# A change to a kernel

A Trainium2 kernel in raw Bass. Each change is traced through the code before it is run; then its result is given, and at the end why.

## The inputs

From the reference program:

~~~python
kernel_name = 'mk_prb_d2_jaxref_r8_58c9eb'
~~~

The reference program's inputs, by name, type and shape:

~~~text
L0_attn_hidden_states: float32 [2, 1024, 128]
L0_attn_q_w: float32 [768, 128]
L0_attn_k_w: float32 [768, 128]
L0_attn_v_w: float32 [192, 128]
L0_attn_a_w: float32 [6, 128]
L0_attn_b_w: float32 [6, 128]
L0_attn_g_w: float32 [192, 128]
L0_attn_o_w: float32 [128, 192]
L0_attn_conv_q_w: float32 [768, 4]
L0_attn_conv_k_w: float32 [768, 4]
L0_attn_conv_v_w: float32 [192, 4]
L0_attn_A_log: float32 [6]
L0_attn_dt_bias: float32 [6]
L0_attn_norm_weight: float32 [192]
L0_ffn_Wqkv: float32 [6, 128, 3072]
L0_ffn_q_scale: float32 [6, 64]
L0_ffn_k_scale: float32 [6, 64]
L0_ffn_Wo: float32 [6, 1024, 128]
L0_ffn_ln_g: float32 [6, 128]
L0_ffn_ln_b: float32 [6, 128]
L0_ffn_W1: float32 [6, 128, 682]
L0_ffn_b1: float32 [6, 682]
L0_ffn_W2: float32 [6, 341, 128]
L0_ffn_b2: float32 [6, 128]
L1_attn_Wq: float32 [128, 128]
L1_attn_bq: float32 [128]
L1_attn_Wk: float32 [128, 128]
L1_attn_bk: float32 [128]
L1_attn_Wv: float32 [128, 128]
L1_attn_bv: float32 [128]
L1_attn_Wo: float32 [128, 128]
L1_attn_bo: float32 [128]
L1_ffn_col_emb: float32 [16, 128]
L1_ffn_gate_w1: float32 [128, 64]
L1_ffn_gate_b1: float32 [64]
L1_ffn_gate_w2: float32 [64, 16]
L1_ffn_gate_b2: float32 [16]
L1_ffn_W_cols: float32 [16, 128, 32]
L1_ffn_b_cols: float32 [16, 32]
L1_ffn_proj_w: float32 [512, 128]
L1_ffn_proj_b: float32 [128]
L1_ffn_ln_g: float32 [128]
L1_ffn_ln_b: float32 [128]
~~~

## The kernel

This version passes the check below. Parts that the changes do not touch are left out, as marked.

~~~python
from contextlib import ExitStack
from dataclasses import dataclass
import numpy as np
import concourse.bass as bass
from concourse import mybir
F32 = mybir.dt.float32
BF16 = mybir.dt.bfloat16
I32 = mybir.dt.int32
ALU = mybir.AluOpType
ACT = mybir.ActivationFunctionType
AX = mybir.AxisListType.X
P = 128
BATCH, SEQ, D = 2, 1024, 128
NT = BATCH * SEQ // P
TB = SEQ // P
NEG = -1e30
EXP_MAX = 87.0
def buffers(nc, ctx):
    taken = []
    def sb(name, shape, dt=F32):
        return ctx.enter_context(nc.sbuf_tensor(name, shape, dt))
    def ps(name, shape, dt=F32):
        return ctx.enter_context(nc.psum_tensor(name, shape, dt))
# ... lines 24 to 31 left out
    return sb, ps, sem
# ... lines 33 to 45 left out
        last = eng.tensor_tensor(y, tmp, y, ALU.mult)
# ... lines 47 to 49 left out
def normalise(nc, x, xn, xnT, ident, tag, begin_loads):
    GT = 4
    with ExitStack() as ctx:
        sb, ps, sem = buffers(nc, ctx)
# ... lines 54 to 86 left out
        def _(act):
            for g in range(NT // GT):
                act.wait_ge(tp_done, g + 1)
                act.activation(xnT(GT * g, GT), tp[g % 2][:].rearrange("p t q -> p (t q)"), ACT.Copy).then_inc(xnT_rdy, 1)
            act.wait_ge(xnT_rdy, NT // GT)
def gated_delta(nc, x, xn, ident, identb, dram, load_inputs):
    with ExitStack() as ctx:
        sb, ps, sem = buffers(nc, ctx)
        kqT = sb("kqT", [P, 2, GH, BATCH * SEQ])
        vT = sb("vT", [P, len(VB), BATCH * SEQ])
        gate = sb("gate", [P, NT, VD])
        beta = sb("beta", [P, NT, GH])
        logdecay = sb("logdecay", [P, NT, GH])
# ... lines 100 to 102 left out
        with ExitStack() as first:
# ... lines 104 to 110 left out
            tri = wsb("d_tri", [P, 3, P])
# ... lines 112 to 117 left out
            with nc.Block() as block:
# ... lines 119 to 122 left out
                def _(pool):
                    pool.memset(xnT[:, :, 0:KCONV - 1], 0.0)
                    pool.memset(vT[:], 0.0).then_inc(cleared, 1)
# ... lines 126 to 132 left out
GH, HK, HV, KCONV = 6, 128, 32, 4
KD, VD = GH * HK, GH * HV
VB = [(0, 128), (128, VD - 128)]
NBLK = 2 * GH + len(VB)
LEVELS = 7
FIRST, LAST = 4, LEVELS - 1
# ... lines 139 to 143 left out
AMT = 4
def delta_inputs(nc, ident, xnT, qT, kT, vT, gate, beta, rinv, decay, weights):
    beta, logdecay = beta
    with ExitStack() as ctx:
        sb, ps, sem = buffers(nc, ctx)
        w_qkv, w_abg, w_conv, dt_bias, a_log, tri, w_ld = weights
# ... lines 150 to 164 left out
        sums = norms[1]
# ... lines 166 to 185 left out
        def rows(f):
# ... lines 187 to 195 left out
        def _(pe):
            pe.wait_ge(w_ld, 96)
            pe.wait_ge(init, 1)
            with pe.Fori(0, BATCH) as b:
                for f in range(NBLK):
# ... lines 201 to 209 left out
                    if f >= 2:
# ... lines 211 to 215 left out
                        for c in range(SEQ // 512):
                            mm = pe.matmul(norms[c][0:2 * GH, :], unit[:, 2 * GH - 1 - head:4 * GH - 1 - head],
                                           sqd[f % 2][:, 512 * c:512 * c + 512], start=(head == 0), stop=(head == 2 * GH - 1),
                                           skip_group_check=True)
# ... lines 220 to 238 left out
        def _(act):
# ... lines 240 to 269 left out
            for t in range(NT):
                act.wait_ge(z_done, t + 1)
                act.activation(gate[:, t, :], zp[t % 2][:, 2 * GH:2 * GH + VD], ACT.Silu)
                act.activation(zab[:, t, :], zp[t % 2][:, 0:2 * GH], ACT.Copy).then_inc(z_rdy, 1)
            act.wait_ge(z_rdy, NT)
            act.wait_ge(gate_step, 1)
            act.activation(beta[:], beta[:], ACT.Exp, scale=-1.0).then_inc(act_step, 1)
            act.activation(a_log[:], a_log[:], ACT.Exp).then_inc(act_step, 1)
            act.wait_ge(gate_step, 3)
            act.activation(e1[:], s1[:], ACT.Exp, scale=-1.0).then_inc(act_step, 1)
            act.wait_ge(sums_done, 1)
            act.activation(decay[:].rearrange("p a t h -> p (a t h)"), sums[:, 0:3 * SMALL], ACT.Exp).then_inc(act_step, 1)
            act.wait_ge(act_step, 4)
        @block.vector
        def _(dve):
# ... lines 285 to 314 left out
            def over(row):
                return row[:].rearrange("p (o h) -> p o h", o=1).to_broadcast([P, NT, GH])
# ... lines 317 to 344 left out
def delta_chunks(nc, spare, ident, identb, kqT, vT, gate, beta, logdecay, rinv, decay, dram):
    with ExitStack() as ctx:
        sb, ps, sem = buffers(nc, ctx)
        tri = sb("c_tri", [P, 3, P])
        causal = sb("c_causal", [P, P], BF16)
        blocks = sb("c_blocks", [P, LAST - FIRST, P], BF16)
        gain = sb("c_gain", [P, NT, GH])
        fade = sb("c_fade", [P, NT, GH])
        unnorm = sb("c_unnorm", [P, NT, GH])
        minus = sb("c_minus", [P, NT, GH])
        m1 = sb("c_m1", [P, GH, P])
        gt = sb("c_gt", [P, GH, P])
        amt = [sb(f"c_amt{i}", [P, GH, 2, P]) for i in range(AMT)]
        atm = [sb(f"c_atm{i}", [P, GH, P]) for i in range(LAST - FIRST)]
# ... lines 359 to 367 left out
        state = [sb(f"c_state{i}", [P, GH, HV]) for i in range(BATCH)]
        def carved(at, n, width):
            return spare[:, at:at + n * width].rearrange("p (h v) -> p h v", h=n)
        kn = carved(0, GH, P)
        bv = [carved(GH * P + VD * i, GH, HV) for i in range(2)]
        out = [carved(GH * P + VD * (2 + i), GH, HV) for i in range(2)]
# ... lines 374 to 383 stand in the diff
         u_done, u_rdy, w_done, t_rdy, ttf_rdy, tt_done, tt_rdy, kT_done, kn_rdy, po_done, r_rdy, x_done, x_rdy,
         od_done, s_dec, s_rdy, o_rdy, out_rdy) = (sem("c_" + s) for s in (
            "const_ld small_rdy scaled init cleared m1_rdy v_done bv_rdy gam_done gt_rdy kq_done amt_rdy atm_rdy "
            "ao_done bm_ld bx_step bx_rdy xo_done inv_ld "
            "u_done u_rdy w_done t_rdy ttf_rdy tt_done tt_rdy kT_done kn_rdy po_done r_rdy x_done x_rdy "
            "od_done s_dec s_rdy o_rdy out_rdy").split())
        UNITS = BATCH * TB
        HALF = GH // 2
        PAIRS = GH // 2
        block = ctx.enter_context(nc.Block())
        def has(m):
            return 0 <= m < UNITS
        def place(m):
            return m % BATCH, m % BATCH * TB + m // BATCH
        def tokens(m):
            b, t = place(m)
            return slice(P * t, P * t + P)
        def half(a):
# ... lines 402 to 407 stand in the diff
            return x[..., odd, :]
        def blocked(x, l):
            lead = " ".join("abc"[:len(x.shape) - 1])
            return x.rearrange(f"{lead} (n s) -> {lead} n s", s=1 << l)
        def at_level(m, l, a):
            return 2 * (LAST - FIRST + 1) * m + 2 * (l - FIRST) + a + 1
        def at_turn(m, l, a):
            return 2 * (LAST - FIRST + 1) * m + 2 * (l - FIRST + 1) + a + 1
        def at_change(m, l, a):
            return 2 * (LAST - FIRST) * m + 2 * (l - FIRST) + a + 1
# ... lines 418 to 421 left out
        def per_head(small, m, n):
            t = place(m)[1]
            return small[:, t:t + 1, :].rearrange("p o h -> p h o").to_broadcast([P, GH, n])
        @block.sync
        def _(sp):
            sp.dma_start(tri[:], dram["d_tri"]).then_inc(const_ld, 16)
            sp.dma_start(causal[:], dram["d_causal"]).then_inc(const_ld, 16)
            sp.dma_start(blocks[:], dram["d_blocks"][:, FIRST:LAST, :]).then_inc(const_ld, 16)
            sp.dma_start(eye[:], dram["ident"][0:BLK, 0:BLK].rearrange("(o i) c -> o i c", o=1).broadcast_to([PROBS, BLK, BLK]))\
              .then_inc(const_ld, 16)
# ... lines 432 to 435 left out
            def blocks_in(m):
                sp.wait_ge(amt_rdy, PAIRS * m + PAIRS)
                if m >= 2:
                    sp.wait_ge(bm_ld, 16 * (m - 1))
                sp.dma_start(rows_of(lower_out[m % 2]), amt[m % AMT][:, :, 0, :]).then_inc(ao_done, 16)
# ... lines 441 to 455 left out
            for m in range(UNITS):
                if has(m + 1):
                    blocks_in(m + 1)
                inverses_back(m)
        @block.tensor
# ... lines 461 to 506 stand in the diff
                if l < LAST:
                    pe.wait_ge(atm_rdy, (LAST - FIRST) * m + l - FIRST + 1)
                if l == FIRST:
                    pe.wait_ge(inv_ld, 16 * (m + 1))
# ... lines 511 to 517 stand in the diff
                    else:
                        mm = pe.matmul(bank[P // 2:P, k, :], amt[m % AMT][0:P // 2, h, 0, P // 2:P], inv[m % 2][0:P // 2, h, 0:P // 2],
                                       start=True, stop=True, skip_group_check=True)
                mm.then_inc(u_done, 1)
            def turn_inverse(m, l, a):
                if l < FIRST:
                    pe.wait_ge(inv_ld, 16 * (m + 1))
                else:
                    pe.wait_ge(t_rdy, at_change(m, l, a))
                for k in range(HALF):
                    mm = pe.transpose(heads(t_ps[a])[:, k, :], inv[m % 2][:, HALF * a + k, :], ident[:])
                mm.then_inc(tt_done, 1)
            def left(m, l, a):
                pe.wait_ge(u_rdy, at_level(m, l, a))
                pe.wait_ge(tt_rdy, at_turn(m, l - 1, a))
                if l == FIRST and m >= 1:
                    pe.wait_ge(ttf_rdy, 2 * (m - 1) + a + 1)
                for k in range(HALF):
                    h = HALF * a + k
                    w = heads(w_ps[a], P // 2)
                    if l < LAST:
                        mm = pe.matmul(w[:, k, :], invT[m % 2][:, h, :], u[:, h, :], start=True, stop=True, skip_group_check=True)
                    else:
                        mm = pe.matmul(w[0:P // 2, k, :], u[P // 2:P, h, :], invT[m % 2][P // 2:P, h, P // 2:P], start=True, stop=True,
                                       skip_group_check=True)
                mm.then_inc(w_done, 1)
            def from_state(m, p):
                b = place(m)[0]
                if p == 0 and m >= 1:
                    pe.wait_ge(s_rdy, m)
                    pe.wait_ge(o_rdy, m)
                for h in (2 * p, 2 * p + 1):
                    for a in range(2):
                        mm = pe.matmul(s_ps[:, VD * a + HV * h:VD * a + HV * h + HV], kqT[:, a, h, tokens(m)], state[b][:, h, :],
                                       start=True, stop=True, skip_group_check=True)
                mm.then_inc(po_done, 1)
            def solve(m, a):
                pe.wait_ge(r_rdy, m + 1)
                pe.wait_ge(ttf_rdy, 2 * m + a + 1)
                for h in range(HALF * a, HALF * a + HALF):
                    mm = pe.matmul(s_ps[:, HV * h:HV * h + HV], invT[m % 2][:, h, :], rhs[:, h, :], start=True, stop=True,
                                   skip_group_check=True)
                mm.then_inc(x_done, 1)
            def to_state(m, p):
                pe.wait_ge(x_rdy, m + 1)
                pe.wait_ge(kn_rdy, 2 * m + 2)
                for h in (2 * p, 2 * p + 1):
                    pe.matmul(s_ps[:, VD + HV * h:VD + HV * h + HV], kn[:, h, :], xd[:, h, :], start=True, stop=True, skip_group_check=True)
                    mm = pe.matmul(s_ps[:, HV * h:HV * h + HV], amt[m % AMT][:, h, 1, :], xs[:, h, :], start=True, stop=True,
                                   skip_group_check=True)
                mm.then_inc(od_done, 1)
            pe.wait_ge(const_ld, 64)
            pe.wait_ge(init, 1)
            for s in range(-3, UNITS + 1):
# ... lines 572 to 593 left out
                for a in range(2):
                    if has(s):
                        lower(s, FIRST + 1, a)
                        turn_inverse(s, FIRST, a)
                    if has(s - 1):
                        to_state(s - 1, a)
                for a in range(2):
                    if has(s):
                        left(s, FIRST + 1, a)
# ... lines 603 to 606 left out
                for a in range(2):
                    if has(s):
                        lower(s, LAST, a)
                        turn_inverse(s, FIRST + 1, a)
                for a in range(2):
                    if has(s):
                        left(s, LAST, a)
        @block.scalar
        def _(act):
# ... lines 616 to 622 stand in the diff
                    act.wait_ge(x_done, 2 * (m - 1))
                act.activation(invT[m % 2][:, half(a), :], heads(t_ps[a]), ACT.Copy).then_inc(tt_rdy, 1)
            def keep_keys(m, a):
# ... lines 626 to 637 stand in the diff
                for a in range(2):
                    if has(s):
                        keep_turned(s, FIRST - 1, a)
                if has(s + 3):
                    decay_factors(s + 3, 1)
                for a in range(2):
                    if has(s):
                        keep_lower(s, FIRST, a)
                    if has(s - 1):
                        keep_keys(s - 1, a)
                for l in range(FIRST + 1, LAST + 1):
# ... lines 649 to 653 left out
        def _(dve):
            def residual(m):
                t = place(m)[1]
                po = s_ps[:, 0:2 * VD].rearrange("p (a h v) -> p a h v", a=2, h=GH)
                dve.wait_ge(po_done, PAIRS * m + PAIRS)
                if m >= 2:
                    dve.wait_ge(out_rdy, m - 1)
                dve.tensor_tensor(out[m % 2], po[:, 1], per_head(decay[:, 0], m, HV), ALU.mult)
                if m >= 1:
                    dve.wait_ge(x_done, 2 * m)
                dve.wait_ge(bv_rdy, m + 1)
                for h in range(GH):
                    last = dve.scalar_tensor_tensor(rhs[:, h, :], po[:, 0, h, :], minus[:, t, h:h + 1], bv[m % 2][:, h, :], ALU.mult, ALU.add)
                last.then_inc(r_rdy, 1)
            def solution(m):
                x = heads(s_ps, HV, GH)
                dve.wait_ge(x_done, 2 * m + 2)
                if m >= 1:
                    dve.wait_ge(od_done, PAIRS * m)
                dve.tensor_copy(xs, x)
                dve.tensor_tensor(xd[:], x, per_head(fade, m, HV), ALU.mult).then_inc(x_rdy, 1)
            def advance(m):
                b = place(m)[0]
                dve.wait_ge(od_done, PAIRS * m + PAIRS)
                dve.wait_ge(s_dec, m + 1)
                dve.wait_ge(r_rdy, m + 1)
                dve.tensor_tensor(state[b][:], heads(s_ps, HV, GH, VD), state[b][:], ALU.add).then_inc(s_rdy, 1)
                dve.tensor_tensor(out[m % 2], heads(s_ps, HV, GH), out[m % 2], ALU.add).then_inc(o_rdy, 1)
            def take_values(m):
# ... lines 683 to 689 stand in the diff
                if m >= AMT:
                    dve.wait_ge(od_done, PAIRS * (m - AMT + 1))
                    dve.wait_ge(atm_rdy, (LAST - FIRST) * (m - AMT + 1))
                    dve.wait_ge(ao_done, 16 * (m - AMT + 1))
                    dve.wait_ge(u_done, at_level(m - AMT, LAST, 1))
                t = place(m)[1]
# ... lines 696 to 702 stand in the diff
                dve.wait_ge(w_done, at_level(m, l, a))
                w = heads(w_ps[a], P // 2)
                if l < LAST:
                    part = columns(inv[m % 2][:, half(a), :], l, 0)
                    dve.tensor_tensor(part, part, blocked(w, l), ALU.subtract).then_inc(t_rdy, 1)
                else:
                    part = invT[m % 2][0:P // 2, half(a), P // 2:P]
                    dve.tensor_tensor(part, part, w[0:P // 2], ALU.subtract).then_inc(ttf_rdy, 1)
            r_k = rinv[:, GH:2 * GH, :].rearrange("p h t -> p t h")
            dve.memset(inv[0][:], 0.0).then_inc(cleared, 1)
            dve.tensor_tensor(gain[:], beta[:], r_k, ALU.mult).then_inc(small_rdy, 1)
            for b in range(BATCH):
                last = dve.memset(state[b][:], 0.0)
            last.then_inc(init, 1)
            dve.tensor_scalar(minus[:], decay[:, 0], -1.0, None, ALU.mult)
            dve.reciprocal(unnorm[:], r_k).then_inc(small_rdy, 1)
            dve.wait_ge(small_rdy, 2)
            dve.tensor_tensor(gain[:], gain[:], r_k, ALU.mult).then_inc(small_rdy, 1)
            dve.wait_ge(small_rdy, 3)
            dve.tensor_tensor(fade[:], gain[:], decay[:, 1], ALU.mult).then_inc(small_rdy, 1)
            dve.wait_ge(small_rdy, 4)
            def level(m, l):
                dve.wait_ge(amt_rdy, PAIRS * m + PAIRS)
                if m >= 1:
                    dve.wait_ge(u_done, at_level(m - 1, l, 1))
                mask = blocks[:, l - FIRST, :].rearrange("p (o t) -> p o t", o=1).to_broadcast([P, GH, P])
                dve.tensor_tensor(atm[l - FIRST][:], amt[m % AMT][:, :, 0, :], mask, ALU.mult).then_inc(atm_rdy, 1)
            dve.wait_ge(const_ld, 64)
            for s in range(-3, UNITS + 1):
                for p in range(PAIRS):
                    if has(s + 2):
                        weigh(s + 2, p)
                if has(s - 1):
                    residual(s - 1)
                for a in range(2):
                    if has(s):
                        change(s, FIRST, a)
                if has(s - 1):
                    solution(s - 1)
                if has(s + 1):
                    level(s + 1, FIRST)
                for a in range(2):
                    if has(s):
                        change(s, FIRST + 1, a)
                if has(s - 1):
                    advance(s - 1)
                if has(s + 1):
                    take_values(s + 1)
                    level(s + 1, FIRST + 1)
                for a in range(2):
                    if has(s):
                        change(s, LAST, a)
            dve.wait_ge(out_rdy, UNITS)
        @block.gpsimd
        def _(pool):
            def over(mask):
                return mask.rearrange("p (o t) -> p o t", o=1).to_broadcast([P, GH, P])
            def sums(m):
                if m >= 1:
                    pool.wait_ge(gam_done, 2 * m)
                pool.tensor_tensor(m1[:], over(tri[:, 0, :]), per_head(logdecay, m, P), ALU.mult).then_inc(m1_rdy, 1)
            def block_inverse(m, lo, hi):
                mine = bx[m % 2]
                def step(ins, k):
                    ins.then_inc(bx_step, 1)
                    pool.wait_ge(bx_step, (2 * BLK - 1) * m + k)
                if lo == 0:
                    pool.wait_ge(const_ld, 64)
                    pool.wait_ge(bm_ld, 16 * (m + 1))
                    if m >= 2:
                        pool.wait_ge(xo_done, 32 + 16 * (m - 1))
                    step(pool.tensor_copy(mine[:], eye[:]), 1)
                for j in range(lo, hi):
                    n, w = BLK - 1 - j, j + 1
                    factor = bm[m % 2][:, j, j + 1:BLK].rearrange("p (i o) -> p i o", o=1).to_broadcast([PROBS, n, w])
                    step(pool.tensor_tensor(bt[:, 0:n, 0:w], factor, mine[:, j:j + 1, 0:w].to_broadcast([PROBS, n, w]), ALU.mult), 2 * j + 2)
# ... lines 779 to 782 left out
            def fade_state(m):
                b = place(m)[0]
                pool.wait_ge(po_done, PAIRS * m + PAIRS)
                if m >= 2:
                    pool.wait_ge(s_rdy, m - 1)
                pool.tensor_tensor(state[b][:], state[b][:], per_head(decay[:, 2], m, HV), ALU.mult).then_inc(s_dec, 1)
            def gated(m):
                t = place(m)[1]
                tile = gate[:, t, :].rearrange("p (h v) -> p h v", h=GH)
                pool.wait_ge(o_rdy, m + 1)
                pool.tensor_tensor(tile, out[m % 2], tile, ALU.mult).then_inc(out_rdy, 1)
            pool.wait_ge(const_ld, 64)
            sums(0)
            r_q = rinv[:, 0:GH, :].rearrange("p h (t o) -> p t h o", o=1).to_broadcast([P, NT, GH, HV])
            gates = gate[:].rearrange("p t (h v) -> p t h v", h=GH)
            pool.tensor_tensor(gates, gates, r_q, ALU.mult).then_inc(scaled, 1)
            pool.wait_ge(small_rdy, 4)
            pool.wait_ge(scaled, 1)
            for s in range(-3, UNITS + 1):
                if has(s - 1):
                    fade_state(s - 1)
                if has(s + 4):
                    sums(s + 4)
                if has(s + 2):
                    block_inverse(s + 2, 0, BLK - 1)
                if has(s - 1):
                    gated(s - 1)
def delta_outputs(nc, x, ident, og, dram):
    PAIR, QUAD = 2, 4
    with ExitStack() as ctx:
        sb, ps, sem = buffers(nc, ctx)
        nw = sb("o_nw", [P, len(VB)])
# ... lines 815 to 820 left out
        tp = [ps(f"o_tp{i}", [P, PAIR, len(VB), P]) for i in range(3)]
        yp = [ps(f"o_yp{i}", [P, QUAD, D]) for i in range(NT // QUAD)]
# ... lines 823 to 826 left out
        def _(sp):
            sp.dma_start(wo[:], dram["d_wo"]).then_inc(w_ld, 16)
            for c, (c0, cn) in enumerate(VB):
                sp.dma_start(nw[0:cn, c:c + 1], dram["d_nw"][:, c0:c0 + cn].rearrange("o d -> d o")).then_inc(w_ld, 16)
# ... lines 831 to 846 left out
        def _(pool):
            pool.wait_ge(w_ld, 16 * (1 + len(VB)))
            for c, (c0, cn) in enumerate(VB):
                pool.tensor_scalar(wo[0:cn, c, :], wo[0:cn, c, :], nw[0:cn, c:c + 1], None, ALU.mult).then_inc(wo_rdy, 1)
# ... lines 851 to 885 left out
def delta_constants():
    r, t = np.arange(P)[:, None], np.arange(P)[None, :]
    tri = np.stack([r <= t, r > t, np.ones((P, P), bool)], 1).astype(np.float32)
    causal = np.where(t < r, np.float32(NEG), np.float32(0))
    blocks = np.stack([(r // (2 * n) == t // (2 * n)) & (t % (2 * n) >= n) & (r % (2 * n) < n)
# ... lines 891 to 901 left out
DEPTH, HEADS, DH, WIN = 6, 16, 64, 32
# ... lines 903 to 906 left out
FB = [(0, 128), (128, 128), (256, DFF - 256)]
# ... lines 908 to 914 left out
WPARTS = [(0, 1300), (1300, 2600), (2600, 3900), (3900, NWC)]
# ... lines 916 to 927 left out
def local_layers(nc, x, h0, ident, identb, dram):
    with ExitStack() as ctx:
        sb, ps, sem = buffers(nc, ctx)
# ... lines 931 to 964 left out
        S = ps("l_S", [P, HEADS, 2 * WIN])
        T = [ps(f"l_T{i}", [P, 512]) for i in range(2)]
        O = [ps(f"l_O{i}", [P, 512]) for i in range(2)]
        const_ld = sem("l_const_ld")
# ... lines 969 to 983 left out
        g_done, gl_rdy, a_done, u_rdy, f_done, f_rdy, edge_rdy, side_rdy = (sem("l_" + s) for s in (
# ... lines 985 to 998 left out
        def has(m):
            return 0 <= m < TILES
        @block.sync
        def _(sp):
            def weights(layer, part):
                c0, c1 = WPARTS[part]
                sp.dma_start(wts[layer % 2][:, c0:c1], dram["l_wts"][layer, :, c0:c1]).then_inc(w_ld[layer % 2], 16)
# ... lines 1006 to 1029 left out
            sp.dma_start(maskb[:], dram["l_mask"]).then_inc(const_ld, 16)
# ... lines 1031 to 1044 left out
        def _(pe):
# ... lines 1046 to 1102 left out
            def values(m):
# ... lines 1104 to 1113 left out
                if group_at(n, 3) is not None:
                    pe.wait_ge(gl_rdy, 3 * group_at(n, 3) + 3)
                    pe.wait_ge(u_rdy, 3 * group_at(n, 3) + 1)
# ... lines 1117 to 1120 left out
                for pair in range(HP):
                    for wd in range(NWIN):
                        for e in range(2):
# ... lines 1124 to 1128 left out
                            last = pe.matmul(O[e][WIN * wd:WIN * wd + WIN, DH * pair:DH * pair + DH],
                                             pT[r, pair, WIN * wd:WIN * wd + WIN], keys, start=True, stop=True,
                                             skip_group_check=True)
                last.then_inc(pv_done, 1)
            def turn_outputs(m):
                pe.wait_ge(oS_rdy, 2 * m + 2)
                for half in range(2):
                    if m + 2 < TILES:
                        pe.wait_ge(qkT_rdy, 4 * (m + 2) + half + 3)
# ... lines 1138 to 1160 left out
            def bank_free(n, bank):
                if has(n + 1):
                    pe.wait_ge(v_rdy, 2 * (n + 1) + bank + 1)
                else:
                    pe.wait_ge(oS_rdy, 2 * min(n, TILES) - 1 + bank)
# ... lines 1166 to 1181 left out
            def gates(k, i):
                c0, cn = FB[i]
                c = C_W1 + DFF + c0
                pe.matmul(O[i % 2][0:cn, :], wts[(k // 4) % 2][:, c:c + cn], xnT[:], start=True, stop=True).then_inc(g_done, 1)
            def linears(k, i):
                c0, cn = FB[i]
                c = C_W1 + c0
                pe.matmul(O[(i + 1) % 2][0:cn, :], wts[(k // 4) % 2][:, c:c + cn], xnT[:], start=True, stop=True).then_inc(a_done, 1)
            def narrow(k):
                pe.wait_ge(u_rdy, 3 * k + 3)
# ... lines 1192 to 1207 left out
            pe.wait_ge(const_ld, 16)
            for n in range(FIRST_SLOT, LAST_SLOT + 1):
# ... lines 1210 to 1251 left out
                if group_at(n, 3) is not None:
# ... lines 1253 to 1255 left out
                    pe.wait_ge(u_rdy, 3 * k + 1)
# ... lines 1257 to 1266 left out
        def _(act):
# ... lines 1268 to 1273 left out
            def keep_pT(m, half):
                act.wait_ge(pT_done, 2 * m + 2 - half)
                if m >= 1:
                    act.wait_ge(pv_done, m)
                act.activation(pT[:, 4 * half:4 * half + 4, :].rearrange("p a q -> p (a q)"), T[half][:], ACT.Copy).then_inc(pT_rdy, 1)
            def exps(m):
                act.wait_ge(sd_rdy, m + 1)
                act.activation(sd[m % 2][:], sd[m % 2][:], ACT.Exp).then_inc(e_rdy, 1)
            def keep_outputs(m):
# ... lines 1283 to 1285 left out
                for e in range(2):
                    act.activation(oS[:, e, :], O[e][:], ACT.Copy).then_inc(oS_rdy, 1)
            def keep_oT(m):
                if m >= 1:
                    act.wait_ge(y_done, m)
                for half in range(2):
                    act.wait_ge(oT_done, 2 * m + half + 1)
                    act.activation(oT[:, 4 * half:4 * half + 4, :].rearrange("p a q -> p (a q)"), T[half][:], ACT.Copy).then_inc(oT_rdy, 1)
            def keep_qkT(m, c):
# ... lines 1295 to 1305 left out
                act.activation(dst, src, ACT.Copy).then_inc(qkT_rdy, 1)
            def keep_v(m):
# ... lines 1308 to 1311 left out
                for e in range(2):
                    act.wait_ge(v_done, 2 * m + e + 1)
                    act.activation(vn[m % 2][:, e, :], O[e][:], ACT.Copy).then_inc(v_rdy, 1)
            def keep_x(k):
                act.wait_ge(x_done, k + 1)
                act.wait_ge(xn_rdy, k)
                act.activation(xt[:].rearrange("p a d -> p (a d)"), O[0][:], ACT.Copy).then_inc(x_rdy, 1)
# ... lines 1319 to 1330 left out
            def gelu(k, i):
                cn = FB[i][1]
                act.wait_ge(g_done, 3 * k + i + 1)
                act.wait_ge(u_rdy, 3 * k)
                act.activation(gl[0:cn, i, :], O[i % 2][0:cn, :], ACT.Gelu,
                               bias=wts[(k // 4) % 2][0:cn, C_B1 + i:C_B1 + i + 1]).then_inc(gl_rdy, 1)
            banks = (T[0], T[1], O[0], O[1])
            for g in range(4):
                b, c = group_cols(g)
                act.wait_ge(h0_done, g + 1)
                act.activation(H[0:DH, b, c:c + 512], banks[g][0:DH, :], ACT.Copy).then_inc(h0_rdy, 1)
# ... lines 1342 to 1381 left out
        def _(dve):
            def rope(m, j):
# ... lines 1384 to 1398 left out
                dve.tensor_tensor(rot_b[:, j, :].rearrange("p (a e d) -> p a e d", a=8, e=2), swapped,
                                  sins.to_broadcast([P, 8, 2, DH // 2]), ALU.mult).then_inc(rope_rdy, 1)
# ... lines 1401 to 1412 left out
            def sums(m):
                dve.wait_ge(e_rdy, m + 1)
                if m >= 1:
                    dve.wait_ge(p_rdy, m)
                dve.tensor_reduce(rs[:], sd[m % 2][:], AX, ALU.add).then_inc(rs_sum, 1)
                dve.wait_ge(rs_sum, m + 1)
                dve.reciprocal(rs[:], rs[:]).then_inc(rs_rdy, 1)
# ... lines 1420 to 1445 left out
            def product(k, i):
                cn = FB[i][1]
# ... lines 1448 to 1450 left out
                dve.scalar_tensor_tensor(u[0:cn, i, :], O[(i + 1) % 2][0:cn, :], wts[(k // 4) % 2][0:cn, C_B1 + 3 + i:C_B1 + 4 + i],
                                         gl[0:cn, i, :], ALU.add, ALU.mult).then_inc(u_rdy, 1)
# ... lines 1453 to 1523 left out
        def _(pool):
# ... lines 1525 to 1589 left out
            def table(layer, a):
                pool.wait_ge(tab_ld[layer % 2], 32 * (layer // 2 + 1))
                pool.tensor_tensor(tab[layer % 2][:, a, :, :], tab[layer % 2][:, a, :, :],
                                   scales[layer % 2][:, a:a + 1, :].to_broadcast([P, TB, DH]), ALU.mult).then_inc(tab_rdy, 1)
# ... lines 1594 to 1614 left out
def local_layer_constants():
    half = np.arange(0, DH, 2, dtype=np.float32)
# ... lines 1617 to 1629 left out
    mask = np.where(out | first, np.float32(NEG), np.float32(0))
# ... lines 1631 to 1638 left out
    for f, (c0, cn) in enumerate(FB):
# ... lines 1640 to 1646 left out
AH, AD = 16, D // 16
SPAN = 3 * P
QUADS, GROUP = 4, 4
VW, VS = 32, 16
RING = 3
def windowed_attention(nc, x, xn, xnT, ident, dram, load_mixture):
    with ExitStack() as ctx:
        sb, ps, sem = buffers(nc, ctx)
# ... lines 1655 to 1659 left out
        mask = sb("a_mask", [P, SPAN])
# ... lines 1661 to 1691 left out
        def has(t):
            return 0 <= t < NT
# ... lines 1694 to 1705 left out
        def _(pe):
            def scores(t, h):
# ... lines 1708 to 1711 left out
                for piece in range(P // VW):
                    c0, c1 = reach(t, piece)
# ... lines 1714 to 1717 left out
            def turned(t, h):
# ... lines 1719 to 1724 left out
                for piece in range(P // VW):
                    c0, c1 = reach(t, piece)
# ... lines 1727 to 1737 left out
            def values(t, quads):
# ... lines 1739 to 1742 left out
                for j in quads:
                    for a in range(lo, hi + 1):
                        for g in range(GROUP):
                            h = GROUP * j + g
                            q0 = P * (1 - a)
                            mm = pe.matmul(o_ps[VW * g:VW * g + VW, P * j:P * j + P], v[:, t + a, VS * h:VS * h + VW],
                                           pT[(t + a) % RING][:, h, q0:q0 + P], start=(a == lo), stop=(a == hi),
                                           skip_group_check=True)
# ... lines 1751 to 1757 left out
            def turn_heads(t):
                pe.wait_ge(on_rdy, t + 1)
                pe.transpose(o_ps[:, 0:P], on[:], ident[:]).then_inc(onT_done, 1)
# ... lines 1761 to 1771 left out
            for c in range(NC):
                if c >= 2:
                    pe.wait_ge(v_rdy, c - 1)
                for k in range(4):
                    t = 4 * c + k
                    mm = pe.matmul(t_ps[c % 2][:, P * k:P * k + P], xnT[:, P * t:P * t + P], w[:, 2 * QUADS, :], start=True, stop=True,
                                   skip_group_check=True)
# ... lines 1779 to 1813 left out
        def _(act):
# ... lines 1815 to 1820 left out
            def weights(t, h):
                c0, c1 = cols(t)
# ... lines 1823 to 1826 left out
                act.activation(pT[t % RING][:, h, c0:c1], t_ps[(AH * t + h) % BANKS][:, c0:c1], ACT.Exp).then_inc(p_rdy, 1)
            def keep_out(t):
                act.wait_ge(pv_done, 2 * t + 2)
                act.wait_ge(ot_done, t)
                act.activation(oS[:], o_ps[:], ACT.Copy).then_inc(oS_rdy, 1)
            def keep_heads(t):
                act.wait_ge(onT_done, t + 1)
                act.wait_ge(y_done, t)
                act.activation(onT[:], o_ps[:, 0:P], ACT.Copy).then_inc(onT_rdy, 1)
# ... lines 1836 to 1844 left out
        def _(dve):
            def maxima(t, h):
                n = AH * t + h
                c0, c1 = cols(t)
# ... lines 1849 to 1860 left out
            def divide(t):
                heads = m_ps[:].rearrange("q (h e) -> q h e", h=AH)
                dve.wait_ge(ot_done, t + 1)
                dve.reciprocal(inv[:], heads[:, :, AD]).then_inc(inv_rdy, 1)
# ... lines 1865 to 1900 left out
        def _(pool):
# ... lines 1902 to 1904 left out
            def clear(t, j):
                lo, hi = near(t)
                heads = slice(GROUP * j, GROUP * j + GROUP)
# ... lines 1908 to 1929 left out
def attention_constants():
    i, j = np.arange(P)[:, None], np.arange(P)[None, :]
    mask = np.stack([j < i, np.zeros((P, P), bool), j > i], 1)
# ... lines 1933 to 1950 left out
def mixture_weights(nc, ctx, dram):
    sb, ps, sem = buffers(nc, ctx)
# ... lines 1953 to 1957 left out
    rows = sb("m_rows", [P, 3, D])
# ... lines 1959 to 1969 left out
def column_mixture(nc, x, xn, xnT, ident, dram, mixture):
    with ExitStack() as ctx:
        sb, ps, sem = buffers(nc, ctx)
        w, pw, gw1, gw2, bcol = mixture.w, mixture.pw, mixture.gw1, mixture.gw2, mixture.bcol
        rows, emb, spread, order, loaded = mixture.rows, mixture.emb, mixture.spread, mixture.order, mixture.loaded
# ... lines 1975 to 2006 left out
        def over(small, n):
            return small.rearrange("p (t o) -> p t o", o=1).to_broadcast([P, small.shape[1], n])
# ... lines 2009 to 2218 left out
def program(nc, dram):
    with ExitStack() as ctx:
        sb, ps, sem = buffers(nc, ctx)
        x = sb("x", [P, NT, D])
        xn = sb("xn", [P, NT, D])
        ident = sb("ident", [P, P])
        identb = sb("identb", [P, P], BF16)
# ... lines 2226 to 2238 left out
def kernel(L0_attn_hidden_states, L0_attn_q_w, L0_attn_k_w, L0_attn_v_w, L0_attn_a_w, L0_attn_b_w, L0_attn_g_w, L0_attn_o_w,
# ... lines 2240 to 2252 left out
    tri, causal, blocks = delta_constants()
# ... lines 2254 to 2277 left out
~~~

## The check

Each version is built for the chip and then run in the instruction-level simulator with its race detector on. The run must end, and the outputs must be finite and agree with the reference within bounds. A version can fail by a data race, a semaphore race, a deadlock, NaN or inf, wrong values, a read of memory that it has not written, or a refusal by the build. The simulator fills memory that was never written with NaN and refuses most reads of bytes that still belong to an earlier tile.

## Change 1, to the kernel above

~~~diff
--- before.py
+++ after.py
@@ -374,10 +374,10 @@
         rhs = carved(GH * P + VD * 4, GH, HV)
         xs = carved(GH * P + VD * 5, GH, HV)
         xd = sb("c_xd", [P, GH, HV])
-        u_ps = [ps(f"c_ups{a}", [P, 512]) for a in range(2)]
+        u_ps = ps("c_ups", [P, 512])
         w_ps = [ps(f"c_wps{a}", [P, 512]) for a in range(2)]
         t_ps = [ps(f"c_tps{a}", [P, 512]) for a in range(2)]
-        g_ps = ps("c_gps", [P, 512])
+        g_ps = [ps(f"c_gps{i}", [P, 512]) for i in range(2)]
         s_ps = ps("c_sps", [P, 512])
         (const_ld, small_rdy, scaled, init, cleared, m1_rdy, v_done, bv_rdy, gam_done, gt_rdy, kq_done, amt_rdy, atm_rdy,
          ao_done, bm_ld, bx_step, bx_rdy, xo_done, inv_ld,
@@ -402,6 +402,8 @@
             return slice(HALF * a, HALF * a + HALF)
         def heads(bank, n=P, k=HALF, at=0):
             return bank[:, at:at + k * n].rearrange("p (h t) -> p h t", h=k)
+        def pieces(a):
+            return heads(u_ps, P // 2, HALF, HALF * P // 2 * a)
         def columns(x, l, odd):
             lead = " ".join("abc"[:len(x.shape) - 1])
             x = x.rearrange(f"{lead} (n e s) -> {lead} n e s", e=2, s=1 << l)
@@ -461,46 +463,45 @@
         def _(pe):
             def turn_values(m):
                 if has(m - 2):
-                    pe.wait_ge(kn_rdy, 2 * (m - 2) + 2)
+                    pe.wait_ge(kn_rdy, 2 * (m - 2) + 1)
                 else:
-                    pe.wait_ge(gt_rdy, 2 * (m + 2) + 2)
+                    pe.wait_ge(gt_rdy, 2 * (m + 2) + 1)
                 for c, (c0, cn) in enumerate(VB):
-                    mm = pe.transpose(g_ps[:, c0:c0 + cn], vT[0:cn, c, tokens(m)], ident[0:cn, 0:cn])
+                    mm = pe.transpose(g_ps[1][:, c0:c0 + cn], vT[0:cn, c, tokens(m)], ident[0:cn, 0:cn])
                 mm.then_inc(v_done, 1)
             def turn_keys(m, a):
-                if a == 1:
-                    pe.wait_ge(kn_rdy, 2 * m + 1)
-                elif has(m + 4):
-                    pe.wait_ge(gt_rdy, 2 * (m + 4) + 2)
+                if has(m + 4):
+                    pe.wait_ge(gt_rdy, 2 * (m + 4) + a + 1)
                 elif has(m + 3):
-                    pe.wait_ge(amt_rdy, PAIRS * (m + 4))
-                elif has(m + 1):
+                    pe.wait_ge(amt_rdy, PAIRS * (m + 3) + a + 2)
+                elif a == 0 and has(m + 1):
                     pe.wait_ge(bv_rdy, m + 2)
                 else:
-                    pe.wait_ge(kn_rdy, 2 * m)
+                    pe.wait_ge(kn_rdy, 2 * m - 1 + a)
                 for k in range(HALF):
-                    mm = pe.transpose(heads(g_ps)[:, k, :], kqT[:, 0, HALF * a + k, tokens(m)], ident[:])
+                    mm = pe.transpose(heads(g_ps[1 - a])[:, k, :], kqT[:, 0, HALF * a + k, tokens(m)], ident[:])
                 mm.then_inc(kT_done, 1)
             def decays(m, a):
                 pe.wait_ge(m1_rdy, m + 1)
-                if a == 1:
-                    pe.wait_ge(gt_rdy, 2 * m + 1)
-                elif m >= 1:
-                    pe.wait_ge(amt_rdy, PAIRS * m)
-                pe.matmul(heads(g_ps), identb[:], causal[:].rearrange("p (o t) -> p o t", o=1).to_broadcast([P, HALF, P]),
+                if m >= 1:
+                    pe.wait_ge(amt_rdy, PAIRS * (m - 1) + a + 2)
+                bank = heads(g_ps[1 - a])
+                pe.matmul(bank, identb[:], causal[:].rearrange("p (o t) -> p o t", o=1).to_broadcast([P, HALF, P]),
                           start=True, stop=False, skip_group_check=True)
-                pe.matmul(heads(g_ps), tri[:, 1, :], m1[:, half(a), :], start=False, stop=True, skip_group_check=True)\
+                pe.matmul(bank, tri[:, 1, :], m1[:, half(a), :], start=False, stop=True, skip_group_check=True)\
                   .then_inc(gam_done, 1)
             def products(m, p):
-                if p == 0 and m >= 2:
+                if p == 0:
+                    pe.wait_ge(gt_rdy, 2 * m + 2)
+                    if m >= 4:
+                        pe.wait_ge(kn_rdy, 2 * (m - 4) + 2)
+                elif p == 1 and m >= 2:
                     pe.wait_ge(bv_rdy, m - 1)
-                elif p == 0:
-                    pe.wait_ge(gt_rdy, 2 * m + 2)
-                else:
-                    pe.wait_ge(amt_rdy, PAIRS * m + p)
+                elif p == 2:
+                    pe.wait_ge(amt_rdy, PAIRS * m + 1)
                 for k in range(2):
                     h = 2 * p + k
-                    mm = pe.matmul(g_ps[:, 2 * P * k:2 * P * k + 2 * P], kqT[:, 0, h, tokens(m)], kqT[:, :, h, tokens(m)],
+                    mm = pe.matmul(g_ps[p % 2][:, 2 * P * k:2 * P * k + 2 * P], kqT[:, 0, h, tokens(m)], kqT[:, :, h, tokens(m)],
                                    start=True, stop=True, skip_group_check=True)
                 mm.then_inc(kq_done, 1)
             def lower(m, l, a):
@@ -511,7 +512,7 @@
                 else:
                     pe.wait_ge(t_rdy, at_change(m, l - 1, a))
                 for k in range(HALF):
-                    h, bank = HALF * a + k, heads(u_ps[a], P // 2)
+                    h, bank = HALF * a + k, pieces(a)
                     if l < LAST:
                         mm = pe.matmul(bank[:, k, :], atm[l - FIRST][:, h, :], columns(inv[m % 2][:, h, :], l, 0), start=True, stop=True,
                                        skip_group_check=True)
@@ -616,7 +617,7 @@
             def keep_lower(m, l, a):
                 rows = slice(0, P) if l < LAST else slice(P // 2, P)
                 act.wait_ge(u_done, at_level(m, l, a))
-                act.activation(u[rows, half(a), :], heads(u_ps[a], P // 2)[rows], ACT.Copy).then_inc(u_rdy, 1)
+                act.activation(u[rows, half(a), :], pieces(a)[rows], ACT.Copy).then_inc(u_rdy, 1)
             def keep_turned(m, l, a):
                 act.wait_ge(tt_done, at_turn(m, l, a))
                 if l < FIRST and m >= 2:
@@ -626,12 +627,12 @@
                 act.wait_ge(kT_done, 2 * m + a + 1)
                 if m >= 1:
                     act.wait_ge(od_done, PAIRS * m)
-                act.activation(kn[:, half(a), :], heads(g_ps), ACT.Copy).then_inc(kn_rdy, 1)
+                act.activation(kn[:, half(a), :], heads(g_ps[1 - a]), ACT.Copy).then_inc(kn_rdy, 1)
             def decay_factors(m, a):
                 act.wait_ge(gam_done, 2 * m + a + 1)
                 if m >= 1:
                     act.wait_ge(amt_rdy, PAIRS * m)
-                act.activation(gt[:, half(a), :], heads(g_ps), ACT.Exp).then_inc(gt_rdy, 1)
+                act.activation(gt[:, half(a), :], heads(g_ps[1 - a]), ACT.Exp).then_inc(gt_rdy, 1)
             for s in range(-3, UNITS + 1):
                 if has(s + 3):
                     decay_factors(s + 3, 0)
@@ -683,7 +684,7 @@
                 dve.wait_ge(v_done, m + 1)
                 if m >= 2:
                     dve.wait_ge(r_rdy, m - 1)
-                dve.tensor_tensor(bv[m % 2], heads(g_ps, HV, GH), per_head(unnorm, m, HV), ALU.mult).then_inc(bv_rdy, 1)
+                dve.tensor_tensor(bv[m % 2], heads(g_ps[1], HV, GH), per_head(unnorm, m, HV), ALU.mult).then_inc(bv_rdy, 1)
             def weigh(m, p):
                 dve.wait_ge(kq_done, PAIRS * m + p + 1)
                 dve.wait_ge(gt_rdy, 2 * m + 2)
@@ -696,7 +697,7 @@
                 for k in range(2):
                     h = 2 * p + k
                     both = gt[:, h:h + 1, :].to_broadcast([P, 2, P])
-                    last = dve.scalar_tensor_tensor(amt[m % AMT][:, h], g_ps[:, 2 * P * k:2 * P * k + 2 * P].rearrange("p (a t) -> p a t", a=2),
+                    last = dve.scalar_tensor_tensor(amt[m % AMT][:, h], g_ps[p % 2][:, 2 * P * k:2 * P * k + 2 * P].rearrange("p (a t) -> p a t", a=2),
                                                     gain[:, t, h:h + 1], both, ALU.mult, ALU.mult)
                 last.then_inc(amt_rdy, 1)
             def change(m, l, a):
~~~

### Trace

1. The diff, hunk by hunk.
 - Allocation: `u_ps` goes from two banks to one, and `g_ps` from one bank to a list of two.
 - `pieces(a)`: a view of `u_ps` at column 192·a, three pieces of 64 fp32.
 - `turn_values`, `turn_keys`, `decays`, `products`: banks `g_ps[1]`, `g_ps[1 - a]` and `g_ps[p % 2]`, with new thresholds on `kn_rdy`, `gt_rdy`, `amt_rdy` and `bv_rdy`.
 - `lower`: writes `pieces(a)` instead of `u_ps[a]`.
 - `keep_lower`: reads `pieces(a)`.
 - `keep_keys`, `decay_factors`, `take_values`, `weigh`: follow the new banks of `g_ps`.

2. Space. Before: u 2, w 2, t 2, g 1, s 1, so 8 banks. After: u 1, w 2, t 2, g 2, s 1, so 8 again. Each tensor is 512 fp32, 2 KiB, one bank. `pieces(0)` covers columns 0..191 and `pieces(1)` covers 192..383, inside the bank. `HALF * P // 2 * a` is 3·128//2·a = 192·a. The shapes stay [P, 3, 64]. PSUM fits.

3. `g_ps[1]` holds `decays(m,0)`, `turn_keys(m,0)`, `turn_values(m)` and `products(m,1)`. Does any write land before the preceding read ends? The visible offsets are ACT `decay_factors(s + 3, ...)`, `keep_keys(s - 1, ...)`, DVE `weigh(s + 2, p)` and `take_values(s + 1)`. PE's own call order (lines 572 to 593) is partly left out, so the thresholds have to carry the check.
 - `decays(m,0)` waits `amt_rdy` >= 3(m-1)+2, so `weigh(m-1,1)` has read the bank.
 - `turn_keys(m,0)` waits `gt_rdy` >= 2(m+4)+1, so the a = 0 exponentials of m+4 have been taken.
 - `turn_values(m)` waits `kn_rdy` >= 2(m-2)+1, so keys (m-2, 0) have been copied.
 - `products(m,1)` with m >= 2 waits `bv_rdy` >= m-1, so values m-2 have been read.
 For unit 5 these read: amt 14, then keys(1,0) with gt 11, values(3) with kn 3, products(5,1) with bv 4. The chain closes.

4. `g_ps[0]` holds `decays(m,1)`, `turn_keys(m,1)`, `products(m,0)` and `products(m,2)`.
 - `decays(5,1)` waits amt 15, after `weigh(4,2)`.
 - `turn_keys(1,1)` waits gt 12.
 - `products(5,0)` waits gt 12 and kn 4, so keys(1,1) have been copied.
 - `products(5,2)` waits amt 16, after `weigh(5,0)`.
 Each write follows the last read of that bank.

5. First and last trips. `products(0,0)` waits gt 2, which covers both halves of the decays, so `products(0,1)` needs no further wait. `products(1,1)` is covered by gt 4. `turn_values(0)` waits gt 5, after the a = 0 decays of unit 2.
 At the tail `turn_keys(12,a)` waits amt 47 and 48, the readers of p = 1 and p = 2 of unit 15. `turn_keys(13,0)` waits bv 15 and `turn_keys(13,1)` waits kn 26. `turn_keys(14,0)` waits bv 16. `turn_keys(15,a)` waits kn 29 and 30. All are the previous users of their banks.

6. Could the new waits deadlock? `products(m,0)` newly waits `kn_rdy` 2(m-4)+2. For m = s+2 those are keys of s-2, which ACT's loop keeps one trip earlier, at `keep_keys(s - 1, a)`. The other g thresholds are at or below the former ones, apart from the regrouped `products` waits: gt 2m+2 is produced from decays(m), which `weigh(m, p)` needs anyway. No cycle appears in the printed lines.

7. Now `u_ps`. Previously `lower(m,l,0)` and `lower(m,l,1)` wrote different banks. Now they write disjoint columns of one bank. ACT reads half 0 with
 `act.wait_ge(u_done, at_level(m, l, a))` then `act.activation(u[rows, half(a), :], pieces(a)[rows], ACT.Copy)`.
 Does PE wait for that read before writing half 1? For FIRST+1 the PE loop is `lower(s, FIRST + 1, a)`, `turn_inverse(s, FIRST, a)`, `to_state(s - 1, a)`, over a = 0 and 1. Take m = 0. `lower(0,5,0)` raises `u_done` to at_level(0,5,0) = 2·0+2·1+0+1 = 3, and ACT may start reading columns 0..191. PE goes on to `turn_inverse(0,4,0)`, which waits `t_rdy` >= 1, then `lower(0,5,1)`, which waits `atm_rdy` >= 2 and `t_rdy` >= at_change(0,4,1) = 2.

8. Do those counts imply the ACT read? `t_rdy` 2 is DVE's `change(0, FIRST, 1)`, which waits on `w_done` of level 4. That depends on `u_rdy` values 1 and 2, the level-4 copies. `atm_rdy` comes from `level(...)`, which depends on `amt_rdy` and `u_done`. None depends on `u_rdy` 3, the level-5 half-0 copy. The only `u_rdy` wait printed in PE is in `left`, `pe.wait_ge(u_rdy, at_level(m, l, a))`, and `left(0,5,0)` is issued after both halves of `lower`.

9. Does `to_state(s - 1, 0)` order it from s = 1 on? It waits `x_rdy` and `kn_rdy` >= 2(s-1)+2. ACT issues `keep_keys(s - 1, a)` before the loop over levels FIRST+1..LAST, so those increments precede the level-5 copies and order nothing here. At s = 0 `has(-1)` is false anyway.

10. The last level repeats this: `lower(s, LAST, 0)`, `turn_inverse(s, FIRST + 1, 0)`, `lower(s, LAST, 1)`. `lower(0,6,1)` waits `t_rdy` at_change(0,5,1) = 4, which descends from the level-5 copies. ACT's read of half 0 at `u_done` 5 remains unordered. At LAST both accesses lie on partitions 64..127, so the quadrants match; at lower levels all four are shared. The level-FIRST call order in PE is left out and is not needed.

11. Are disjoint columns enough? The Trainium skill's PSUM page says TensorE writing while ScalarE reads the same bank and 32-partition quadrant collides even at disjoint columns, and that PSUM must be guarded by bank and quadrant. It is a hardware error, not an arbitration. Here the copy is released by half 0's completion exactly as PE proceeds to half 1. Values would not otherwise break: every `lower` matmul has `start=True, stop=True`, so clearing bits of the whole bank destroys no sum, and the halves' bytes stay distinct.

12. Weighing. The two-bank `g_ps` rotation closes on its thresholds, space fits and no deadlock shows. The merged `u_ps` leaves PE's half-1 write unordered with ACT's half-0 read of the same bank and quadrants, in every unit at levels 5 and 6. The forecast is a PSUM bank conflict reported as a data race at `lower` against `keep_lower`.

Verdict before the run: it fails with a data race (chance of passing: 10 in 100).

### Result

The version failed with a data race.

~~~text
PsumBankConflict: PSUM bank conflict (core 0): Activation READ(c_ups) and the earlier PE WRITE(c_ups) both use PSUM bank 0, partitions 0-31, and nothing orders them: the earlier instruction is PE instruction #203 and engine Activation is only synchronized with PE instructions through #200.
Prior Instruction I-1519 :  PE Matmult out=[dt.float32@c_ups_set+320:[[512, 128], [1, 64]]] in=[dt.float32@c_inv0_set+640:[[768, 128], [32, 4], [1, 16]], dt.float32@c_atm0_set+640:[[768, 128], [1, 128]]] start_tensor_calc=True stop_tensor_calc=True tile_size=(128, 128) tile_position=(0, 0)  update:S[c_u_done]++1
Current Instruction I-3941 : ACT Activation wait:S[c_u_done]>=1 out=[dt.float32@c_u_set:[[384, 128], [1, 192]]] in=[dt.float32@c_ups_set:[[512, 128], [1, 192]], 0, 1, 0] func=ActivationFunctionType.Copy  update:S[c_u_rdy]++1
~~~

## Trying a fix

Steps 7 and 8 found it. The message shows it already at level FIRST: Activation's `c_u_done` >= 1 covers PE #200, while #203 writes `c_ups` +320 = 192 + 128, half 1's third piece. `keep_lower` must wait for both halves; `left` then protects its reads.

~~~diff
--- before.py
+++ after.py
@@ -617,5 +617,5 @@
             def keep_lower(m, l, a):
                 rows = slice(0, P) if l < LAST else slice(P // 2, P)
-                act.wait_ge(u_done, at_level(m, l, a))
+                act.wait_ge(u_done, at_level(m, l, 1))
                 act.activation(u[rows, half(a), :], pieces(a)[rows], ACT.Copy).then_inc(u_rdy, 1)
             def keep_turned(m, l, a):
~~~

Both copies now follow both writes. `left(m, l, 1)` waits for the second copy before the next level's `lower`, in printed order for FIRST+1 to LAST and likely elsewhere. A deadlock needs PE, between the halves, to await something ACT issues after its first copy; `turn_inverse` and `to_state` do not. PE #200 to #203 leaves room for only half 1's three matmuls in unit 0. Left-out calls for s - 1 and the two-bank `g_ps` chain remain the risk. Chance of passing: 86 in 100.

The patched version passed the check.

The run confirms that holding both copies until both halves are written ends the conflict; the patched version was not run on a chip. It cures the fault and keeps the merged bank. It gives up overlapping half 0's copy with `turn_inverse` and `to_state` between the halves. "`keep_lower` must wait" is too strong: a `u_rdy` wait in `lower` before half 1 could also order the pair. The try's test for a deadlock left out the first copy itself: with this patch, a PE wait for that copy between the halves would also deadlock, so the two orders exclude each other. The forecast guessed at left-out calls.

## Why change 1 failed

The deciding rule, from the Trainium skill's PSUM page and the detector, is that a bank and quadrant is guarded as a whole, so disjoint columns do not help. Two `u_ps` banks protected these lines before the change. A chip could be harmed where the two accesses overlap in time: that page reports a hardware collision error, with mostly wrong data for the reader.

The trace in hindsight. The forecast before the first run was right. Steps 7 and 8 decided it, and step 11 supplied the rule. The trace showed the race at levels 5 and 6; the run met the same fault earlier, at level 4 of unit 0, whose call order step 10 set aside as not needed. Step 6's "at or below the former ones" is not a comparison of counts everywhere: `turn_keys(m, 1)` moved from `kn_rdy` to `gt_rdy` for m up to 11, and `decays(m, 1)` from `gt_rdy` to `amt_rdy` for m >= 1. The patched version leaves the two-bank `g_ps` lines as they were and passes, which supports steps 3 to 5 for the check. Steps 3 and 6 leaned on PE's partly unprinted call order.

To carry over. When two PSUM tiles are merged into one bank, check that waits order every two accesses by different engines that share a 32-partition quadrant of it; disjoint columns do not separate them.
